# A change to a kernel

A Trainium2 kernel in Tile. Each change is traced through the code before it is run; then its result is given, and at the end why.

## The inputs

The reference program's inputs, by name, type and shape:

~~~text
x: float32 [8, 512, 512]
ctx_2048: float32 [8, 64, 512]
mask_BxS2_bk0: bool [8, 64]
L0_ffn_w1: float32 [2048, 512]
L0_ffn_g1: float32 [512]
L0_ffn_w2: float32 [2048, 512]
L0_ffn_g2: float32 [512]
L0_ffn_w3: float32 [512, 2048]
L0_ffn_g3: float32 [2048]
~~~

## The kernel

This version passes the check below. Parts that the changes do not touch are left out, as marked.

~~~python
from contextlib import ExitStack
import concourse.bass as bass
import concourse.tile as tile
from concourse import mybir
from concourse._compat import with_exitstack
from concourse.masks import make_identity
F32 = mybir.dt.float32
F16 = mybir.dt.float16
I32 = mybir.dt.int32
I16 = mybir.dt.int16
U8 = mybir.dt.uint8
AF = mybir.ActivationFunctionType
ALU = mybir.AluOpType
AX = mybir.AxisListType
P = 128
LN_EPS = 1e-5
EPS = 1e-8
NEG = -1e30
LN2 = 0.6931471805599453
PE, DVE, ACT, POOL, DMA = "PE", "DVE", "ACT", "POOL", "DMA"
class Buffer:
    def __init__(self, plan, pool, tag, shape, dtype, bufs, name, bound):
        self.make = lambda: pool.tile(shape, dtype, tag=tag, name=name, bufs=bufs)
        self.ap, self.name = None, name
        self.tag = tag if bound else None
        if bound:
            plan.slots[tag] = bufs
        self.writes, self.reads = [], []
        self.ops = []
    def __call__(self):
        if self.ap is None:
            self.ap = self.make()
        return self.ap
class Plan:
    SLOT, PATIENCE, IN_FLIGHT = 200, 100, 8
    LANDS, TABLE, COOLS, WARMS = 910, 1283, 1500, 3000
    LOOSE = {"mm"}
    PRICE = {PE: 0, DVE: 4, ACT: 2, POOL: 1, DMA: 0}
    LAGS = {
        PE: {PE: 3, DVE: 200, ACT: 200, POOL: 200, DMA: 150},
        DVE: {PE: 176, DVE: 127, ACT: 160, POOL: 155, DMA: 150},
        ACT: {PE: 180, DVE: 110, ACT: 143, POOL: 130, DMA: 150},
        POOL: {PE: 150, DVE: 74, ACT: 61, POOL: 88, DMA: 100},
        DMA: {PE: 35, DVE: 0, ACT: 0, POOL: 0, DMA: 100},
    }
    def __init__(self):
        self.ops, self.slots, self.buffers = [], {}, []
    def buffer(self, pool, tag, shape, dtype, bufs, name, bound=True):
        b = Buffer(self, pool, tag, shape, dtype, bufs, name, bound)
        self.buffers.append(b)
        return b
    def op(self, engine, cost, run, writes, reads, table=None, other=()):
        me = len(self.ops)
        deps = set()
        pair = lambda x: x if isinstance(x, tuple) else (x, None)
        meets = lambda a, b: a is None or b is None or a == b
        for b, part in map(pair, reads):
            deps.update(o for q, o in b.writes if meets(part, q))
            b.reads.append((part, me))
            b.ops.append(me)
        for b, part in map(pair, writes):
            deps.update(o for q, o in b.writes + b.reads if meets(part, q) and o != me)
            b.writes.append((part, me))
            b.ops.append(me)
        tiles = {id(b): b for b, _ in map(pair, [*writes, *reads])}.values()
        self.ops.append(Op([(engine, cost, run), *other], deps, [b for b in tiles if b.tag], table))
        for d in deps:
            self.ops[d].users.append(me)
        return me
    def forward(self, weight):
        ops = self.ops
        rank = [0] * len(ops)
        for n, o in enumerate(sorted(range(len(ops)), key=lambda o: (weight[o], o))):
            rank[o] = n
        left = [len(o.deps) for o in ops]
        turns = {t: [] for t in self.slots}
        for n, b in enumerate(self.buffers):
            if b.tag and b.ops:
                turns[b.tag].append((min(rank[o] for o in b.ops), n, id(b)))
        turns = {t: [i for _, _, i in sorted(l)] for t, l in turns.items()}
        taken = dict.fromkeys(turns, 0)
        run = Schedule(self)
        open_ops = {}
        def opens(i):
            open_ops[i] = [run.ready(i, way) for way in range(len(ops[i].ways))]
        def claim(i):
            at, seen = 0, {}
            for b in ops[i].tiles:
                if id(b) in run.from_:
                    at = max(at, run.from_[id(b)])
                    continue
                n = seen[b.tag] = seen.get(b.tag, -1) + 1
                got = run.vacant(b.tag)
                if len(got) <= n:
                    return None
                if turns[b.tag][taken[b.tag] + n] != id(b):
                    if b.tag not in self.LOOSE or len(got) < 2:
                        return None
                at = max(at, got[n][0] + self.SLOT)
            best = None
            for way, ready in enumerate(open_ops[i]):
                engine, cost, _ = ops[i].ways[way]
                start = max(at, ready, run.free[engine])
                if engine == DMA:
                    start = max(start, run.may_issue())
                    cost = cost[0]
                price = start + cost * (1 + self.PRICE[engine])
                if best is None or price < best[0]:
                    best = price, start, way
            return best[1], i, best[2]
        for i, n in enumerate(left):
            if n == 0:
                opens(i)
        for _ in ops:
            can = [c for i in open_ops if (c := claim(i))]
            first = min(can)
            engine = ops[first[1]].ways[first[2]][0]
            _, i, way = min(
                (c for c in can
                 if ops[c[1]].ways[c[2]][0] == engine and c[0] <= first[0] + self.PATIENCE),
                key=lambda c: rank[c[1]],
            )
            run.add(i, way)
            for b in ops[i].tiles:
                t = turns[b.tag]
# ... lines 126 to 132 left out
        return run
    def replay(self, sequence, ways):
        run = Schedule(self)
        for i in sequence:
            if not run.add(i, ways[i]):
                return None
        return run
    def backward(self, run):
        ops = self.ops
        heirs = {id(run.before[id(b)]): b for b in self.buffers if run.before.get(id(b))}
        top = max(run.ends)
        late = [0] * len(ops)
        busy = {e: [] for e in (PE, DVE, ACT, POOL, DMA, None)}
        def latest(engine, at, cost):
            k = 0
            for k, (begin, end) in enumerate([*busy[engine], (-1e9, -1e9)]):
                if begin >= at:
                    continue
                if end <= at - cost:
                    break
                at = min(at, begin)
            busy[engine].insert(k, (at - cost, at))
            return at - cost
        for i in sorted(range(len(ops)), key=lambda i: (-run.starts[i], -i)):
            engine, cost, _ = ops[i].ways[run.ways[i]]
            at = top
            for u in ops[i].users:
                at = min(at, late[u] - self.LAGS[engine][ops[u].ways[run.ways[u]][0]])
            for b in ops[i].tiles:
                if id(b) in heirs:
                    at = min(at, min(late[u] for u in heirs[id(b)].ops) - self.SLOT)
            if engine == DMA:
                issue, gap, move = cost
                at = latest(None, at - self.LANDS, move) - gap
                late[i] = latest(DMA, at, issue)
            else:
                late[i] = latest(engine, at, run.ends[i] - run.begins[i])
        return late
    def order(self):
        weight = list(range(len(self.ops)))
        best = None
        for turn in range(TURNS):
            run = self.forward(weight)
            weight = late = self.backward(run)
            log = [max(run.ends)]
            while run:
                if best is None or max(run.ends) < max(best.ends):
                    best = run
                elif len(log) > 3:
                    break
                run = self.replay(sorted(range(len(late)), key=lambda o: (late[o], o)), run.ways)
                if run:
                    late = self.backward(run)
                    log.append(max(run.ends))
            if DEBUG:
                print("round", turn, log)
        self.plan = best.ways, best.starts, best.ends, best
        return sorted(range(len(self.ops)), key=lambda o: (best.starts[o], o)), best.ways
class Schedule:
    def __init__(self, plan):
        self.plan = plan
        n = len(plan.ops)
        self.ways, self.begins, self.starts, self.ends = ([None] * n for _ in range(4))
        self.free = dict.fromkeys((PE, DVE, ACT, POOL, DMA), 0)
        self.landing, self.wires, self.table, self.cold = [], 0, None, plan.WARMS
        self.slots = {t: [None] * k for t, k in plan.slots.items()}
        self.todo = {id(b): len(set(b.ops)) for b in plan.buffers}
        self.from_, self.until, self.before = {}, {}, {}
    def vacant(self, tag):
        return sorted(
            (self.until[id(b)] if b else 0, k)
            for k, b in enumerate(self.slots[tag]) if b is None or self.todo[id(b)] == 0
        )
    def ready(self, i, way):
        ops, engine = self.plan.ops, self.plan.ops[i].ways[way][0]
        lags = self.plan.LAGS
        return max(
            (self.ends[d] + lags[ops[d].ways[self.ways[d]][0]][engine] for d in ops[i].deps),
            default=0,
        )
    def may_issue(self):
        n = self.plan.IN_FLIGHT
        return self.landing[-n] if len(self.landing) >= n else 0
    def add(self, i, way):
        plan = self.plan
        o = plan.ops[i]
        engine, cost, _ = o.ways[way]
        at = max(self.free[engine], self.ready(i, way))
        for b in o.tiles:
            if id(b) not in self.from_:
                got = self.vacant(b.tag)
                if not got:
                    return False
                until, k = got[0]
                self.before[id(b)] = self.slots[b.tag][k]
                self.slots[b.tag][k] = b
                self.from_[id(b)] = until + plan.SLOT
            at = max(at, self.from_[id(b)])
        if engine == DMA:
            at = max(at, self.may_issue())
        begin = at
        if engine == DMA:
            self.free[DMA] = at + cost[0]
            self.wires = max(self.wires, self.free[DMA] + cost[1]) + cost[2]
            end = self.wires + plan.LANDS
            self.landing.append(end)
        else:
            if engine == ACT and o.table and o.table != self.table:
                at += plan.TABLE if self.table else 0
                self.table = o.table
            if engine == PE:
                if at - self.free[PE] > plan.COOLS:
                    self.cold = at + plan.WARMS
                if at < self.cold:
                    cost = min(2 * cost, cost + self.cold - at)
            end = self.free[engine] = at + cost
        self.ways[i], self.begins[i], self.starts[i], self.ends[i] = way, begin, at, end
        for b in o.tiles:
            self.todo[id(b)] -= 1
            self.until[id(b)] = max(self.until.get(id(b), 0), end)
        return True
class Op:
    def __init__(self, ways, deps, tiles, table):
        self.ways, self.deps, self.tiles, self.table, self.users = ways, deps, tiles, table, []
TURNS = 12
@with_exitstack
def kernel_body(
    ctx: ExitStack,
    tc: tile.TileContext,
    x: bass.AP,
    mem: bass.AP,
# ... lines 264 to 271 left out
):
    nc = tc.nc
    B, S, D = x.shape
    M = mem.shape[1]
    H = w1.shape[0]
    NC = S // P
    ND = D // P
    NH = H // P
    HC = 512
    HW = 1024
    NW = H // HW
    NK = 4
    const = ctx.enter_context(tc.tile_pool(name="const", bufs=1))
    big = ctx.enter_context(tc.tile_pool(name="big", bufs=9))
    small = ctx.enter_context(tc.tile_pool(name="small", bufs=6))
    fp = ctx.enter_context(tc.tile_pool(name="fp", bufs=2))
    att = ctx.enter_context(tc.tile_pool(name="att", bufs=2))
    ps_mm = ctx.enter_context(tc.tile_pool(name="ps_mm", bufs=3, space=bass.MemoryType.PSUM))
    ps_o = ctx.enter_context(tc.tile_pool(name="ps_o", bufs=1, space=bass.MemoryType.PSUM))
    ps_a = ctx.enter_context(tc.tile_pool(name="ps_a", bufs=1, space=bass.MemoryType.PSUM))
    V, A, G, T, Q = nc.vector, nc.scalar, nc.gpsimd, nc.tensor, nc.sync
    plan = Plan()
    op = plan.op
    def fixed(name, shape, dtype=F32):
        return plan.buffer(const, name, shape, dtype, 1, name, bound=False)
    def few(name, n, key, dtype=F32, bufs=6):
        return plan.buffer(small, name, [P, n], dtype, bufs, f"{name}_{key}", bound=False)
    def bcast(ap, shape):
        return ap.rearrange("p (n o) -> p n o", o=1).broadcast_to(shape)
    def tiny(run, writes, reads, pool=True):
        op(DVE, 70, lambda: run(V), writes, reads,
           other=[(POOL, 170, lambda: run(G))] if pool else ())
    ident, ident_h = fixed("ident", [P, P]), fixed("ident_h", [P, P], F16)
    mean_w, ones = fixed("mean_w", [P, P]), fixed("ones", [1, P])
    neg_half = fixed("neg_half", [P, NC])
    means = fixed("means", [P, 3])
    alpha = fixed("alpha", [P, 3])
# ... lines 309 to 311 left out
    g_bc, g3_bc = fixed("g_bc", [P, 2, D]), fixed("g3_bc", [P, H])
    w1T = fixed("w1T", [P, ND, H], F16)
    w2T = fixed("w2T", [P, NK, HC // P * ND, P], F16)
    w3T = fixed("w3T", [P, NH, D], F16)
    def constants():
        op(POOL, 400, lambda: make_identity(nc, ident()), [ident], [])
        op(POOL, 1040,
           lambda: G.dma_start(
               mask_u8().rearrange("p b m -> p (b m)"),
               mask.rearrange("b m -> (b m)").partition_broadcast(P)),
           [mask_u8], [])
        op(DVE, 150, lambda: V.memset(mean_w(), 1.0 / (H * D)), [mean_w], [])
        op(DVE, 150, lambda: V.memset(ones(), 1.0), [ones], [])
        op(DVE, 20, lambda: V.memset(neg_half(), -0.5), [neg_half], [])
        op(DVE, 140, lambda: V.tensor_copy(ident_h(), ident()), [ident_h], [ident])
    def masks():
        keep = plan.buffer(att, "t", [P, B, M], F32, 2, "keep")
        op(DVE, 335, lambda: V.tensor_copy(keep(), mask_u8()), [keep], [mask_u8])
        op(DVE, 335,
           lambda: V.tensor_scalar(mask_bias(), keep(), -NEG, NEG, ALU.mult, ALU.add),
           [mask_bias], [keep])
        op(DVE, 602, lambda: V.tensor_reduce(valid(), keep(), AX.X, ALU.max), [valid], [keep])
    def rsqrt(dst, src, n, writes, reads):
        op(POOL, 300 + 165 * n,
           lambda: G.tensor_tensor(dst(), src(), neg_half()[:, :n], ALU.pow),
           writes, [*reads, neg_half])
    def flip(dst, src, dst_of, src_of, n, rows, name, on_pe):
        if not on_pe:
            op(DMA, (1244, 6, 900 * n * rows // 1024),
               lambda: Q.dma_start_transpose(dst_of(), src_of()), [dst], src if isinstance(src, list) else [src])
            return
        pt = plan.buffer(ps_mm, "mm", [P, n, rows], F16, 3, f"pt_{name}")
        def turn():
            for i in range(n):
                T.transpose(
                    pt()[:, i, :], src_of()[:, i * P : (i + 1) * P], ident_h()[:rows, :rows]
                )
        op(PE, 107 * n, turn, [pt], [*(src if isinstance(src, list) else [src]), ident_h])
        op(DVE, 62 + n * rows * 11 // 21, lambda: V.tensor_copy(dst_of(), pt()), [dst], [pt],
           other=[(ACT, 60 + n * rows * 5 // 6, lambda: A.copy(dst_of(), pt()))])
    raw = {}
    def load_w(i):
        w = (w1, w2, w3)[i]
        def load(k):
            t = raw[i, k]
            if i < 2:
                rows = w[k * (H // NK) : (k + 1) * (H // NK), :]
                Q.dma_start(
                    t().rearrange("p (j d) -> p j d", d=D), rows.rearrange("(j p) d -> p j d", p=P)
                )
            else:
                Q.dma_start(t(), w[k * P : (k + 1) * P, :])
        for k in range(NK):
            raw[i, k] = plan.buffer(big, "big", [P, H], F32, 9, f"raw_{i}_{k}")
            op(DMA, (475, 650, 2913), lambda k=k: load(k), [raw[i, k]], [])
    stat = {}
    def measure_w(i):
        part = few("part", NK, i)
        for k in range(NK):
            t = raw[i, k]
            size = lambda k=k: w3T()[:, NK * k : NK * (k + 1), :].rearrange("p n d -> p (n d)")
            op(ACT, 1893,
               lambda k=k, t=t, size=size: A.activation(
                   size(), t(), AF.Abs, accum_out=part()[:, k : k + 1]),
               [(part, k), (w3T, (k,))], [t],
               other=[(DVE, 2202,
                       lambda k=k, t=t: V.tensor_reduce(
                           part()[:, k : k + 1], t(), AX.X, ALU.add,
                           apply_absolute_value=True))])
            yield
        ws = few("ws", 2, i)
        total, inverse = lambda: ws()[:, 0:1], lambda: ws()[:, 1:2]
        op(DVE, 73, lambda: V.tensor_reduce(total(), part(), AX.X, ALU.add), [(ws, 0)], [part])
        pm = plan.buffer(ps_o, "o", [P, 1], F32, 1, f"pm_{i}")
        op(PE, 250, lambda: T.matmul(pm(), mean_w(), total(), start=True, stop=True),
           [pm], [mean_w, (ws, 0)])
        op(DVE, 70, lambda: V.tensor_scalar(inverse(), pm(), EPS, None, ALU.add), [(ws, 1)], [pm])
        op(DVE, 75, lambda: V.reciprocal(inverse(), inverse()), [(ws, 1)], [])
        op(DVE, 70, lambda: V.tensor_copy(means()[:, i : i + 1], pm()), [(means, i)], [pm])
        stat[i] = ws
        yield
    def quantise_w(i):
        ws = stat[i]
        for k in range(NK):
            t = raw[i, k]
            if i == 1:
                q = lambda k=k: w3T()[:, NK * k : NK * (k + 1), :].rearrange("p n d -> p (n d)")
                place = (w3T, (k,))
            else:
                q = place = plan.buffer(fp, "hT", [P, H], F16, 3, f"tq_{i}_{k}")
            op(ACT, 1893,
               lambda t=t, q=q: A.activation(
                   q().bitcast(I16), t(), AF.Tanh, scale=ws()[:, 1:2]),
               [place], [t, (ws, 1)])
            op(DVE, 602, lambda q=q: V.tensor_copy(q(), q().bitcast(I16)), [place], [],
               other=[(POOL, 1950,
                       lambda q=q: G.tensor_scalar(
                           q(), q().bitcast(I16), 1.0, 0.0, ALU.mult, ALU.add))])
            if i == 1:
                op(DMA, (2140, 6, 1800),
                   lambda k=k, q=q: Q.dma_start_transpose(w2T()[:, k, :, :], q()),
                   [(w2T, k)], [place])
            elif i == 0:
                pt = plan.buffer(ps_mm, "mm", [P, ND, NK, P], F16, 3, f"pw_{i}_{k}")
                def turn(q=q, pt=pt):
                    for d in range(ND):
                        for j in range(NK):
                            at = j * D + d * P
                            T.transpose(pt()[:, d, j, :], q()[:, at : at + P], ident_h())
                op(PE, 900, turn, [pt], [place, ident_h])
                to = lambda k=k: w1T()[:, :, k * HC : (k + 1) * HC]
                from_ = lambda pt=pt: pt().rearrange("p d j h -> p d (j h)")
                op(DVE, 1131, lambda to=to, from_=from_: V.tensor_copy(to(), from_()),
                   [(w1T, k)], [pt],
                   other=[(ACT, 1770, lambda to=to, from_=from_: A.copy(to(), from_()))])
            else:
                op(DMA, (2140, 6, 1800),
                   lambda k=k, q=q: Q.dma_start_transpose(w3T()[:, :, k * P : (k + 1) * P], q()),
                   [(w3T, k), *((w3T, (j,)) for j in range(NK))], [place])
            yield
    def arctanh(first, last):
        w = last - first
        f = few("at_f", 24, first, bufs=2)
        n = few("at_n", 4, first, I32, bufs=2)
        s = lambda: means()[:, first:last]
        c = lambda k: f()[:, k * w : (k + 1) * w]
        i = lambda k: n()[:, k * w : (k + 1) * w]
        DEN, Y, RD, KF, MP, U, LOW, HIGH, U2, SER, RT = range(11)
        given = [(means, k) for k in range(first, last)]
        def v(run, reads=(), pool=True):
            if pool:
                tiny(run, [f, n], list(reads))
            else:
                op(DVE, 75, lambda: run(V), [f, n], list(reads))
        v(lambda e: e.tensor_scalar(c(DEN), s(), -1.0, 1.0, ALU.mult, ALU.add), given)
        op(POOL, 300 + 165 * w,
           lambda: G.tensor_tensor(c(RT), c(DEN), neg_half()[:, :w], ALU.pow), [f], [neg_half])
        v(lambda e: e.reciprocal(c(RD), c(DEN)), pool=False)
        v(lambda e: e.scalar_tensor_tensor(c(Y), s(), 1.0, c(RD), ALU.add, ALU.mult), given, pool=False)
        y = lambda: c(Y).bitcast(I32)
        v(lambda e: e.tensor_scalar(i(0), y(), 23, None, ALU.logical_shift_right), pool=False)
        v(lambda e: e.tensor_scalar(
            i(1), y(), 0x7FFFFF, 0x3F800000, ALU.bitwise_and, ALU.bitwise_or), pool=False)
        v(lambda e: e.tensor_copy(c(KF), i(0)), pool=False)
        v(lambda e: e.tensor_scalar(c(KF), c(KF), -127.0, 0.5 * LN2, ALU.add, ALU.mult))
        m = lambda: i(1).bitcast(F32)
        v(lambda e: e.tensor_scalar(c(MP), m(), 1.0, 1.0, ALU.mult, ALU.add))
        v(lambda e: e.reciprocal(c(MP), c(MP)), pool=False)
        v(lambda e: e.scalar_tensor_tensor(c(U), m(), -1.0, c(MP), ALU.add, ALU.mult), pool=False)
        v(lambda e: e.tensor_scalar(c(LOW), s(), 0.25, None, ALU.is_lt), given, pool=False)
        v(lambda e: e.tensor_scalar(c(HIGH), s(), 0.25, None, ALU.is_ge), given, pool=False)
        v(lambda e: e.tensor_tensor(c(KF), c(KF), c(HIGH), ALU.mult))
        v(lambda e: e.tensor_tensor(c(U), c(U), c(HIGH), ALU.mult))
        v(lambda e: e.tensor_tensor(c(LOW), c(LOW), s(), ALU.mult), given)
        v(lambda e: e.tensor_tensor(c(U), c(U), c(LOW), ALU.add))
        v(lambda e: e.tensor_tensor(c(U2), c(U), c(U), ALU.mult))
        v(lambda e: e.tensor_scalar(c(SER), c(U2), 1.0 / 15, 0.0, ALU.mult, ALU.add))
        for k in (13, 11, 9, 7, 5, 3):
            v(lambda e, k=k: e.scalar_tensor_tensor(
                c(SER), c(SER), 1.0 / k, c(U2), ALU.add, ALU.mult), pool=False)
        v(lambda e: e.scalar_tensor_tensor(c(SER), c(SER), 1.0, c(U), ALU.add, ALU.mult), pool=False)
        v(lambda e: e.tensor_tensor(c(SER), c(SER), c(KF), ALU.add))
        v(lambda e: e.scalar_tensor_tensor(c(SER), c(RT), 0.0, c(SER), ALU.mult, ALU.add), pool=False)
        tiny(lambda e: e.tensor_scalar(
                 alpha()[:, first:last], c(SER), 1.0 / 127, 0.0, ALU.mult, ALU.add),
             [(alpha, k) for k in range(first, last)], [f])
    xs, mts, att_state = {}, {}, {}
    def load_x(b):
        mt = plan.buffer(att, "mem", [P, D], F32, 2, f"mem_{b}")
        for half in range(2):
            op(DMA, (650, 650, 364),
               lambda half=half: Q.dma_start(mt()[half * M : (half + 1) * M, :], mem[b]),
               [(mt, half)], [])
        xt = plan.buffer(big, "big", [P, NC, D], F32, 9, f"x_{b}")
        view = x[b].rearrange("(p c) d -> p c d", c=NC)
        n = 2 if b == 0 else NC
        for c in range(0, NC, n):
            op(DMA, (475, 650, 2913 * n // NC),
               lambda c=c: Q.dma_start(xt()[:, c : c + n, :], view[:, c : c + n, :]),
               [(xt, c + i) for i in range(n)], [])
        mts[b], xs[b] = mt, xt
# ... lines 493 to 540 left out
        at = lambda k: mv()[:, (2 + k) * n : (3 + k) * n]
# ... lines 542 to 576 left out
            def score(c=c, xT=xT):
                for k in range(2 * ND):
                    T.matmul(
                        psc()[:, c, :, :].rearrange("p s m -> p (s m)"),
                        xT()[:, k, :],
                        mT().rearrange("p (s d) m -> p d s m", s=2)[:, k % ND, :, :],
                        start=(k == 0), stop=(k == 2 * ND - 1),
                    )
# ... lines 585 to 587 left out
        part, cost = lambda: sc()[:, lo:hi, :], 62 + 67 * n
# ... lines 589 to 614 left out
        def run():
            for b in batches:
                A.activation(post_state[b][0]()[:, lo:hi, :], att_state[b][4]()[:, lo:hi, :], AF.Exp)
# ... lines 618 to 621 left out
        ms, _, f, _, _, mx = att_state[b]
# ... lines 623 to 625 left out
        rs, part = lambda: mx()[:, NC + lo : NC + hi], lambda: pr()[:, lo:hi, :]
# ... lines 627 to 644 left out
            def read(c=c, po=po):
                for i in range(2):
                    for s in range(2):
                        T.matmul(
                            po()[:, i, :], pT()[:, c + i, :], ms()[:, s, :],
                            start=(s == 0), stop=(s == 1),
                        )
# ... lines 652 to 664 left out
    ready = {}
    def quantise_x(b):
        xt, xf = xs[b], x_sum[b]
        for tiles in ((0,), (1,), (2, 3)) if b == 0 else ((0, 1), (2, 3)):
# ... lines 669 to 672 left out
            RR, AM, QS, FAC = range(4)
# ... lines 674 to 680 left out
            for i, c in enumerate(tiles):
# ... lines 682 to 705 left out
                yield
            tiny(lambda e, rr=rr, ss=ss: e.tensor_scalar(
                     rr(), ss(), (1 + EPS) / D, LN_EPS * EPS, ALU.mult, ALU.add), [(f, RR)], [ss])
            rsqrt(rr, rr, n, [(f, RR)], [])
            ams = [(f, (AM, i)) for i in range(n)]
            rb = lambda rr=rr, n=n: bcast(rr(), [P, n, 2])
            if n == 1:
                flat = lambda am=am: am().rearrange("p i g -> p (i g)")
                op(DVE, 130,
                   lambda flat=flat, rr=rr: V.tensor_scalar(
                       flat(), flat(), rr(), 1e-4, ALU.mult, ALU.max), ams, [(f, RR)])
            else:
                op(DVE, 73, lambda am=am, rb=rb: V.tensor_tensor(am(), am(), rb(), ALU.mult),
                   ams, [(f, RR)])
                op(DVE, 71, lambda am=am: V.tensor_scalar(am(), am(), 1e-4, None, ALU.max), ams, [])
            op(DVE, 94, lambda am=am, qs=qs: V.reciprocal(qs(), am()), [(f, QS)], ams)
            op(DVE, 73,
               lambda qs=qs, rb=rb: V.scalar_tensor_tensor(
                   qs(), qs(), 127.0, rb(), ALU.mult, ALU.mult), [(f, QS)], [(f, RR)])
            op(DVE, 73,
               lambda am=am, fac=fac, n=n: V.tensor_tensor(
                   fac(), am(),
                   alpha()[:, 0:2].rearrange("p (o n) -> p o n", o=1).broadcast_to([P, n, 2]),
                   ALU.mult),
               [(f, FAC)], [*ams, (alpha, 0), (alpha, 1)])
            yield
            for i, c in enumerate(tiles):
                z = zs[i]
                ints = lambda z=z: z().rearrange("p g d -> p (g d)").bitcast(I16)[:, : 2 * D]
                zq = lambda ints=ints: ints().bitcast(F16)
                for g in range(2):
                    way = lambda i=i, g=g, z=z, qs=qs, ints=ints: (
                        ints()[:, g * D : (g + 1) * D], z()[:, g, :], qs()[:, i, g : g + 1])
                    by_act = lambda to, from_, by: A.activation(to, from_, AF.Copy, scale=by)
                    by_pool = lambda to, from_, by: G.tensor_scalar(
                        to, from_, by, 1.0, ALU.mult, ALU.mult)
                    op(ACT, 613, lambda way=way: by_act(*way()), [z], [(f, QS)],
                       other=[(POOL, 671, lambda way=way: by_pool(*way()))])
                op(DVE, 335, lambda ints=ints, zq=zq: V.tensor_copy(zq(), ints()), [z], [],
                   other=[(POOL, 1014,
                           lambda ints=ints, zq=zq: G.tensor_scalar(
                               zq(), ints(), 1.0, 0.0, ALU.mult, ALU.add))])
                zT = plan.buffer(fp, "zT", [P, 2 * ND, P], F16, 5, f"zT_{b}_{c}")
                flip(zT, z, zT, zq, 2 * ND, P, f"z_{b}_{c}", b == 0)
                ready[b, c] = (zT, (f, FAC), lambda i=i, fac=fac: fac()[:, i, :])
                yield
    pending = []
    def start_down():
        b, c, hT, f = pending.pop(0)
        po = plan.buffer(ps_o, "o", [P, D], F32, 1, f"pd_{b}_{c}")
        return b, c, hT, f, po
    def down_quarter(state, q):
        b, c, hT, f, po = state
        def run():
            for n in range(q * NH // 4, (q + 1) * NH // 4):
                T.matmul(
                    po(), hT()[:, n * P : (n + 1) * P], w3T()[:, n, :],
                    start=(n == 0), stop=(n == NH - 1),
                )
        op(PE, 864, run, [po], [(hT, q // 2), w3T])
        if q < 3:
            return
        xt = xs[b]
        op(DVE, 663,
           lambda: V.scalar_tensor_tensor(
               xt()[:, c, :], po(), f()[:, 6:7], xt()[:, c, :], ALU.mult, ALU.add),
           [(xt, c)], [po, (f, 6)])
        view = out[b].rearrange("(p c) d -> p c d", c=NC)
        if b == B - 1:
            op(DMA, (475, 650, 730), lambda: Q.dma_start(view[:, c, :], xt()[:, c, :]), [], [(xt, c)])
        elif c == NC - 1:
            op(DMA, (475, 650, 2913), lambda: Q.dma_start(view, xt()), [], [xt])
    def up(b, c, between):
        zT, factors, fac = ready.pop((b, c))
        u = f"{b}_{c}"
        h = plan.buffer(big, "big", [P, H], F32, 9, f"h_{u}")
        f = few("hf", 7, u, bufs=8)
        col = lambda k: f()[:, k : k + 1]
        def linear(g, j):
            ps = plan.buffer(ps_mm, "mm", [P, HW], F32, 3, f"p{g}_{u}_{j}")
            wT = (w1T, w2T)[g]
            def weight(d, k):
                if g == 0:
                    return wT()[:, d, k * HC : (k + 1) * HC]
                return wT()[:, k, :, :].rearrange("p (r n) t -> p n r t", n=ND)[:, d, :, :]
            def run():
                for d in range(ND):
                    for k in range(HW // HC):
                        T.matmul(
                            ps()[:, k * HC : (k + 1) * HC], zT()[:, g * ND + d, :],
                            weight(d, j * HW // HC + k), start=(d == 0), stop=(d == ND - 1),
                        )
            op(PE, 1730, run, [ps], [zT, (wT, 2 * j), (wT, 2 * j + 1)])
            return ps
        cols = lambda j: h()[:, j * HW : (j + 1) * HW]
        def gate(j, pa):
            op(ACT, 998,
               lambda: A.activation(cols(j), pa(), AF.Silu, scale=fac()[:, 0:1]),
               [(h, j)], [pa, factors], table="silu")
        def combine(j, pb):
            op(DVE, 1196,
               lambda: V.scalar_tensor_tensor(
                   cols(j), pb(), fac()[:, 1:2], cols(j), ALU.mult, ALU.mult),
               [(h, j)], [pb, factors])
            sq = plan.buffer(fp, "sq", [P, HW], F16, 1, f"sq_{u}_{j}")
            op(ACT, 1040,
               lambda: A.activation(
                   sq(), cols(j), AF.Square, scale=float(H) ** -0.5, accum_out=col(j)),
               [sq, (f, j)], [(h, j)])
            gain = lambda e: e.tensor_tensor(
                cols(j), cols(j), g3_bc()[:, j * HW : (j + 1) * HW], ALU.mult)
            op(POOL, 2303, lambda: gain(G), [(h, j)], [g3_bc],
               other=[(DVE, 1135, lambda: gain(V))])
        for j in range(NW):
            gate(j, linear(0, j))
            between(2 * j)
            combine(j, linear(1, j))
            between(2 * j + 1)
        tiny(lambda e: e.scalar_tensor_tensor(col(3), col(0), EPS, col(1), ALU.add, ALU.add),
             [(f, 3)], [(f, 0), (f, 1)], pool=False)
        rsqrt(lambda: col(3), lambda: col(3), 1, [(f, 3)], [])
        op(DVE, 2202,
           lambda: V.tensor_reduce(col(2), h(), AX.X, ALU.max, apply_absolute_value=True),
           [(f, 2)], [h])
        op(DVE, 129, lambda: V.tensor_scalar(col(4), col(2), col(3), 1e-4, ALU.mult, ALU.max),
           [(f, 4)], [(f, 2), (f, 3)])
        op(DVE, 75, lambda: V.reciprocal(col(5), col(4)), [(f, 5)], [(f, 4)])
        op(DVE, 70,
           lambda: V.scalar_tensor_tensor(col(5), col(5), 127.0, col(3), ALU.mult, ALU.mult),
           [(f, 5)], [(f, 3)])
        op(POOL, 150, lambda: G.tensor_tensor(col(6), col(4), alpha()[:, 2:3], ALU.mult),
           [(f, 6)], [(f, 4), (alpha, 2)])
        hi = lambda: h().bitcast(I16)[:, :H]
        hq = lambda: hi().bitcast(F16)
        op(ACT, 1893, lambda: A.activation(hi(), h(), AF.Copy, scale=col(5)), [h], [(f, 5)])
        op(DVE, 602, lambda: V.tensor_copy(hq(), hi()), [h], [])
        hT = plan.buffer(fp, "hT", [P, H], F16, 3, f"hT_{u}")
# ... lines 843 to 848 left out
        pending.append((b, c, hT, f))
    def whole(*steps):
        for s in steps:
            for _ in s:
                pass
# ... lines 854 to 856 left out
    load_w(0)
    for g, src in enumerate((g1, g2)):
        op(DMA, (475, 650, 730), lambda g=g, src=src: Q.dma_start(g_bc()[:, g, :], src.partition_broadcast(P)),
           [(g_bc, g)], [])
    for tiles in (range(0, 2), range(2, 4)):
        whole(pre(0, tiles), expo(0, tiles=tiles), post(0, tiles))
    whole(measure_w(0), quantise_w(0))
    load_w(1)
    op(DMA, (475, 650, 2913), lambda: Q.dma_start(g3_bc(), g3.partition_broadcast(P)), [g3_bc], [])
    arctanh(0, 1)
    whole(measure_w(1))
    arctanh(1, 2)
    whole(quantise_x(0))
    whole(quantise_w(1))
    load_w(2)
    load_x(1)
    def once(f, *a):
        f(*a)
        yield
    STEPS = {"measure_w": NK + 1, "quantise_w": NK, "pre": 8, "expo": 1, "post": 3, "half": 5, "once": 1}
    jobs = []
    def job(first, last, *gens):
        def chain():
            for g in gens:
                yield from g
        jobs.append([first, last, sum(STEPS[g.__name__] for g in gens), chain()])
    def during(b):
        t = 4 * NC * b
# ... lines 885 to 912 left out
    def half(z):
        for _ in range(5):
            yield next(z, None)
    LAG = 3
# ... lines 917 to 921 left out
            def between(q):
                nonlocal quarters
                if state is not None:
                    down_quarter(state, q)
                for j in jobs:
                    first, last, left, gen = j
                    if first <= quarters <= last:
                        n = -(-left // (last - quarters + 1))
                        for _ in range(n):
                            next(gen)
                        j[2] -= n
                        if quarters == last:
                            assert next(gen, None) is None
                quarters += 1
# ... lines 936 to 940 left out
    order, ways = plan.order()
# ... lines 942 to 946 left out
DEBUG = None
_INS = [
# ... lines 949 to 951 left out
_OUTS = [((8, 512, 512), "float32")]
def kernel(**inputs):
# ... lines 954 to 960 left out
    for name in _INS:
        a = _np.ascontiguousarray(inputs[name])
        arrays[f"in_{name}_dram"] = a
        args.append(nc.dram_tensor(f"in_{name}_dram", a.shape, _mybir.dt.from_np(a.dtype), kind="ExternalInput").ap())
    for i, (shape, dtype) in enumerate(_OUTS):
        dt = _mybir.dt.from_np(_np.dtype(dtype))
        args.append(nc.dram_tensor(f"out_{i}_dram", shape, dt, kind="ExternalOutput").ap())
# ... lines 968 to 972 left out
~~~

## The check

Each version is built for the chip and then run in the instruction-level simulator with its race detector on. The run must end, and the outputs must be finite and agree with the reference within bounds. A version can fail by a data race, a semaphore race, a deadlock, NaN or inf, wrong values, a read of memory that it has not written, or a refusal by the build. The simulator fills memory that was never written with NaN and refuses most reads of bytes that still belong to an earlier tile. Tile gives a tile its slot at its first write; tiles of one tag take their slots in the order in which the code first writes them, while other ready work may be reordered; a deadlock over slots is found when the kernel is built.

## Change 1, to the kernel above

~~~diff
--- before.py
+++ after.py
@@ -34,6 +34,8 @@
 class Plan:
     SLOT, PATIENCE, IN_FLIGHT = 200, 100, 8
     LANDS, TABLE, COOLS, WARMS = 910, 1283, 1500, 3000
+    TURNS = 6
+    MOVES = ()
     LOOSE = {"mm"}
     PRICE = {PE: 0, DVE: 4, ACT: 2, POOL: 1, DMA: 0}
     LAGS = {
@@ -47,6 +49,11 @@
         self.ops, self.slots, self.buffers = [], {}, []
     def buffer(self, pool, tag, shape, dtype, bufs, name, bound=True):
         b = Buffer(self, pool, tag, shape, dtype, bufs, name, bound)
+        self.buffers.append(b)
+        return b
+    def view(self, make, name):
+        b = Buffer(self, None, None, None, None, 1, name, False)
+        b.make = make
         self.buffers.append(b)
         return b
     def op(self, engine, cost, run, writes, reads, table=None, other=()):
@@ -67,7 +74,7 @@
         for d in deps:
             self.ops[d].users.append(me)
         return me
-    def forward(self, weight):
+    def forward(self, weight, bias):
         ops = self.ops
         rank = [0] * len(ops)
         for n, o in enumerate(sorted(range(len(ops)), key=lambda o: (weight[o], o))):
@@ -104,7 +111,7 @@
                 if engine == DMA:
                     start = max(start, run.may_issue())
                     cost = cost[0]
-                price = start + cost * (1 + self.PRICE[engine])
+                price = start + cost * (1 + self.PRICE[engine]) + bias[i][way]
                 if best is None or price < best[0]:
                     best = price, start, way
             return best[1], i, best[2]
@@ -168,26 +175,57 @@
             else:
                 late[i] = latest(engine, at, run.ends[i] - run.begins[i])
         return late
+    def attempt(self, weight, bias):
+        run = self.forward(weight, bias)
+        late = self.backward(run)
+        best, best_late = run, late
+        for n in range(12):
+            run = self.replay(sorted(range(len(late)), key=lambda o: (late[o], o)), run.ways)
+            if not run:
+                break
+            late = self.backward(run)
+            if max(run.ends) < max(best.ends):
+                best, best_late = run, late
+            elif n > 1:
+                break
+        return best, best_late
     def order(self):
         weight = list(range(len(self.ops)))
+        bias = [[0] * len(o.ways) for o in self.ops]
         best = None
-        for turn in range(TURNS):
-            run = self.forward(weight)
-            weight = late = self.backward(run)
-            log = [max(run.ends)]
-            while run:
-                if best is None or max(run.ends) < max(best.ends):
-                    best = run
-                elif len(log) > 3:
-                    break
-                run = self.replay(sorted(range(len(late)), key=lambda o: (late[o], o)), run.ways)
-                if run:
-                    late = self.backward(run)
-                    log.append(max(run.ends))
-            if DEBUG:
-                print("round", turn, log)
-        self.plan = best.ways, best.starts, best.ends, best
-        return sorted(range(len(self.ops)), key=lambda o: (best.starts[o], o)), best.ways
+        for turn in range(self.TURNS):
+            run, weight = self.attempt(weight, bias)
+            if best is None or max(run.ends) < max(best[0].ends):
+                best = run, weight
+        run, weight = best
+        for seed in self.MOVES:
+            self.shake(seed, weight, bias)
+            run, weight = self.attempt(weight, bias)
+        self.plan = run.ways, run.starts, run.ends, run
+        return sorted(range(len(self.ops)), key=lambda o: (run.starts[o], o)), run.ways
+    def shake(self, seed, weight, bias):
+        def rnd(n):
+            nonlocal seed
+            seed = (seed * 1103515245 + 12345) & 0x7FFFFFFF
+            return (seed >> 8) % n
+        rnd(2), rnd(2)
+        kind = rnd(4)
+        if kind == 2:
+            n, first = 1 + rnd(1 << 1 + rnd(7)), rnd(len(weight))
+            by = (rnd(81) - 40) * (50 << rnd(5))
+            for i in range(first, min(len(weight), first + n)):
+                weight[i] += by
+            return
+        width = 5000 + rnd(80) * 1000
+        first, most = rnd(470) * 1000 - width, 200 << rnd(6)
+        for i, w in enumerate(weight):
+            if first <= w < first + width:
+                if kind < 2:
+                    weight[i] += rnd(2 * most + 1) - most
+                elif len(bias[i]) > 1:
+                    for k in range(len(bias[i])):
+                        if rnd(8) == 0:
+                            bias[i][k] = rnd(2 * most + 1) - most
 class Schedule:
     def __init__(self, plan):
         self.plan = plan
@@ -254,7 +292,7 @@
 class Op:
     def __init__(self, ways, deps, tiles, table):
         self.ways, self.deps, self.tiles, self.table, self.users = ways, deps, tiles, table, []
-TURNS = 12
+AHEAD = 2
 @with_exitstack
 def kernel_body(
     ctx: ExitStack,
@@ -362,23 +400,37 @@
             else:
                 Q.dma_start(t(), w[k * P : (k + 1) * P, :])
         for k in range(NK):
-            raw[i, k] = plan.buffer(big, "big", [P, H], F32, 9, f"raw_{i}_{k}")
+            if i == 1 and k < NK // 2:
+                raw[i, k] = plan.view(
+                    lambda k=k: w3T()[:, NH // 2 * k : NH // 2 * (k + 1), :]
+                    .rearrange("p n d -> p (n d)").bitcast(F32), f"raw_{i}_{k}")
+            else:
+                raw[i, k] = plan.buffer(big, "big", [P, H], F32, 9, f"raw_{i}_{k}")
             op(DMA, (475, 650, 2913), lambda k=k: load(k), [raw[i, k]], [])
     stat = {}
     def measure_w(i):
-        part = few("part", NK, i)
-        for k in range(NK):
-            t = raw[i, k]
-            size = lambda k=k: w3T()[:, NK * k : NK * (k + 1), :].rearrange("p n d -> p (n d)")
-            op(ACT, 1893,
-               lambda k=k, t=t, size=size: A.activation(
-                   size(), t(), AF.Abs, accum_out=part()[:, k : k + 1]),
-               [(part, k), (w3T, (k,))], [t],
-               other=[(DVE, 2202,
-                       lambda k=k, t=t: V.tensor_reduce(
-                           part()[:, k : k + 1], t(), AX.X, ALU.add,
+        pieces = [(k, 0, H) for k in range(NK - 1)] + [
+            (NK - 1, at, at + H // 2) for at in range(0, H, H // 2)]
+        part = few("part", NK + 1, i)
+        before = [raw[1, k] for k in range(NK // 2)] if i == 2 else []
+        for n, (k, first, last) in enumerate(pieces):
+            t = lambda k=k, first=first, last=last: raw[i, k]()[:, first:last]
+            if i < 2:
+                size = lambda k=k: w2T()[:, k, :, :].rearrange("p r t -> p (r t)")
+                place = (w2T, k)
+            else:
+                size = lambda k=k: w3T()[:, NK * k : NK * (k + 1), :].rearrange("p n d -> p (n d)")
+                place = (w3T, (k,))
+            op(ACT, 150 + (last - first) * 5 // 6,
+               lambda n=n, t=t, size=size, first=first, last=last: A.activation(
+                   size()[:, first:last], t(), AF.Abs, accum_out=part()[:, n : n + 1]),
+               [(part, n), place, *before], [raw[i, k]],
+               other=[(DVE, 68 + (last - first) * 25 // 24,
+                       lambda n=n, t=t: V.tensor_reduce(
+                           part()[:, n : n + 1], t(), AX.X, ALU.add,
                            apply_absolute_value=True))])
-            yield
+            if n < NK:
+                yield
         ws = few("ws", 2, i)
         total, inverse = lambda: ws()[:, 0:1], lambda: ws()[:, 1:2]
         op(DVE, 73, lambda: V.tensor_reduce(total(), part(), AX.X, ALU.add), [(ws, 0)], [part])
@@ -394,11 +446,7 @@
         ws = stat[i]
         for k in range(NK):
             t = raw[i, k]
-            if i == 1:
-                q = lambda k=k: w3T()[:, NK * k : NK * (k + 1), :].rearrange("p n d -> p (n d)")
-                place = (w3T, (k,))
-            else:
-                q = place = plan.buffer(fp, "hT", [P, H], F16, 3, f"tq_{i}_{k}")
+            q = place = plan.buffer(fp, "hT", [P, H], F16, 3, f"tq_{i}_{k}")
             op(ACT, 1893,
                lambda t=t, q=q: A.activation(
                    q().bitcast(I16), t(), AF.Tanh, scale=ws()[:, 1:2]),
@@ -427,7 +475,8 @@
             else:
                 op(DMA, (2140, 6, 1800),
                    lambda k=k, q=q: Q.dma_start_transpose(w3T()[:, :, k * P : (k + 1) * P], q()),
-                   [(w3T, k), *((w3T, (j,)) for j in range(NK))], [place])
+                   [(w3T, k), *((w3T, (j,)) for j in range(NK)),
+                    *(raw[1, j] for j in range(NK // 2))], [place])
             yield
     def arctanh(first, last):
         w = last - first
@@ -775,52 +824,64 @@
             op(DMA, (475, 650, 730), lambda: Q.dma_start(view[:, c, :], xt()[:, c, :]), [], [(xt, c)])
         elif c == NC - 1:
             op(DMA, (475, 650, 2913), lambda: Q.dma_start(view, xt()), [], [xt])
+    begun = {}
+    def linear(b, c, g, j):
+        zT = ready[b, c][0]
+        ps = plan.buffer(ps_mm, "mm", [P, HW], F32, 3, f"p{g}_{b}_{c}_{j}")
+        wT = (w1T, w2T)[g]
+        def weight(d, k):
+            if g == 0:
+                return wT()[:, d, k * HC : (k + 1) * HC]
+            return wT()[:, k, :, :].rearrange("p (r n) t -> p n r t", n=ND)[:, d, :, :]
+        def run():
+            for d in range(ND):
+                for k in range(HW // HC):
+                    T.matmul(
+                        ps()[:, k * HC : (k + 1) * HC], zT()[:, g * ND + d, :],
+                        weight(d, j * HW // HC + k), start=(d == 0), stop=(d == ND - 1),
+                    )
+        op(PE, 1730, run, [ps], [zT, (wT, 2 * j), (wT, 2 * j + 1)])
+        return ps
+    def gate(b, c, j):
+        if j == 0:
+            begun[b, c] = plan.buffer(big, "big", [P, H], F32, 9, f"h_{b}_{c}")
+        h = begun[b, c]
+        _, factors, fac = ready[b, c]
+        ps = linear(b, c, 0, j)
+        op(ACT, 998,
+           lambda: A.activation(
+               h()[:, j * HW : (j + 1) * HW], ps(), AF.Silu, scale=fac()[:, 0:1]),
+           [(h, j)], [ps, factors], table="silu")
     def up(b, c, between):
-        zT, factors, fac = ready.pop((b, c))
+        _, factors, fac = ready[b, c]
         u = f"{b}_{c}"
-        h = plan.buffer(big, "big", [P, H], F32, 9, f"h_{u}")
         f = few("hf", 7, u, bufs=8)
         col = lambda k: f()[:, k : k + 1]
-        def linear(g, j):
-            ps = plan.buffer(ps_mm, "mm", [P, HW], F32, 3, f"p{g}_{u}_{j}")
-            wT = (w1T, w2T)[g]
-            def weight(d, k):
-                if g == 0:
-                    return wT()[:, d, k * HC : (k + 1) * HC]
-                return wT()[:, k, :, :].rearrange("p (r n) t -> p n r t", n=ND)[:, d, :, :]
-            def run():
-                for d in range(ND):
-                    for k in range(HW // HC):
-                        T.matmul(
-                            ps()[:, k * HC : (k + 1) * HC], zT()[:, g * ND + d, :],
-                            weight(d, j * HW // HC + k), start=(d == 0), stop=(d == ND - 1),
-                        )
-            op(PE, 1730, run, [ps], [zT, (wT, 2 * j), (wT, 2 * j + 1)])
-            return ps
-        cols = lambda j: h()[:, j * HW : (j + 1) * HW]
-        def gate(j, pa):
-            op(ACT, 998,
-               lambda: A.activation(cols(j), pa(), AF.Silu, scale=fac()[:, 0:1]),
-               [(h, j)], [pa, factors], table="silu")
-        def combine(j, pb):
+        ahead = (b, c) in begun
+        def combine(j):
+            h = begun[b, c]
+            cols = lambda: h()[:, j * HW : (j + 1) * HW]
+            ps = linear(b, c, 1, j)
             op(DVE, 1196,
                lambda: V.scalar_tensor_tensor(
-                   cols(j), pb(), fac()[:, 1:2], cols(j), ALU.mult, ALU.mult),
-               [(h, j)], [pb, factors])
+                   cols(), ps(), fac()[:, 1:2], cols(), ALU.mult, ALU.mult),
+               [(h, j)], [ps, factors])
             sq = plan.buffer(fp, "sq", [P, HW], F16, 1, f"sq_{u}_{j}")
             op(ACT, 1040,
                lambda: A.activation(
-                   sq(), cols(j), AF.Square, scale=float(H) ** -0.5, accum_out=col(j)),
+                   sq(), cols(), AF.Square, scale=float(H) ** -0.5, accum_out=col(j)),
                [sq, (f, j)], [(h, j)])
             gain = lambda e: e.tensor_tensor(
-                cols(j), cols(j), g3_bc()[:, j * HW : (j + 1) * HW], ALU.mult)
+                cols(), cols(), g3_bc()[:, j * HW : (j + 1) * HW], ALU.mult)
             op(POOL, 2303, lambda: gain(G), [(h, j)], [g3_bc],
                other=[(DVE, 1135, lambda: gain(V))])
         for j in range(NW):
-            gate(j, linear(0, j))
+            if not ahead:
+                gate(b, c, j)
             between(2 * j)
-            combine(j, linear(1, j))
+            combine(j)
             between(2 * j + 1)
+        h = begun[b, c]
         tiny(lambda e: e.scalar_tensor_tensor(col(3), col(0), EPS, col(1), ALU.add, ALU.add),
              [(f, 3)], [(f, 0), (f, 1)], pool=False)
         rsqrt(lambda: col(3), lambda: col(3), 1, [(f, 3)], [])
@@ -864,9 +925,12 @@
     load_w(1)
     op(DMA, (475, 650, 2913), lambda: Q.dma_start(g3_bc(), g3.partition_broadcast(P)), [g3_bc], [])
     arctanh(0, 1)
+    whole(quantise_x(0))
     whole(measure_w(1))
+    for c in range(AHEAD):
+        for j in range(NW):
+            gate(0, c, j)
     arctanh(1, 2)
-    whole(quantise_x(0))
     whole(quantise_w(1))
     load_w(2)
     load_x(1)
~~~

### Trace

1. Hunks in order.
   - `Plan` constants: `TURNS = 6`, `MOVES = ()`.
   - `view`: an unbound `Buffer` whose `make` is supplied; no pool, no tag.
   - `forward(weight, bias)`: the price gains `bias[i][way]`.
   - `attempt`, `order`, `shake`: the search for an order is rewritten.
   - Global `TURNS` becomes `AHEAD = 2`.
   - `load_w`: raw[1,0] and raw[1,1] become F32 views of `w3T`; the others stay in tag "big" (9 slots).
   - `measure_w`: five pieces, `part` has NK+1 columns, scratch is `w2T` for i<2 and `w3T` for i=2.
   - `quantise_w`: w2 also goes through tag "hT" (3 slots); the w3 transposes also list raw[1,0..1] as written.
   - `linear` and `gate` move out of `up`; `begun` holds h tiles, and `ready` is indexed rather than popped.
   - Main sequence: `quantise_x(0)` moves before `measure_w(1)`; four `gate(0, c, j)` calls precede `arctanh(1, 2)`.

2. Search code. `self.TURNS` is 6, so `best` is set on the first turn. `bias` has one entry per way and stays 0, since `MOVES` is empty and `shake` never runs. `attempt` replays up to 12 times and leaves the loop on a false result. The order returned is sorted by `run.starts`, as before. An earlier start for a dependent op is impossible, because `ready` takes the producer's end plus a non-negative lag. This part keeps the recorded dependencies; it can change the order and the engines chosen.

3. View geometry. With H = 2048 and D = 512, NH = 16 and ND = 4. `w3T` is [128, 16, 512] F16, 16384 bytes per partition. View k covers rows 8k to 8k+7: 8 × 512 = 4096 halves, 8192 bytes, 2048 F32. That equals [P, H]. k=0 takes bytes 0 to 8191, k=1 takes 8192 to 16383. The load's `"p (j d) -> p j d"` splits 2048 into 4 × 512, so both sides match.

4. Can the w3 work overwrite a view still in use? The plan sees the view and `w3T` as different buffers. The Abs pieces of `measure_w(2)` write `*before`, i.e. raw[1,0] and raw[1,1], so they follow all reads by `measure_w(1)` and the Tanh ops. If DVE is chosen instead, `w3T` is not touched. The transposes list `*(raw[1, j] for j in range(NK // 2))`. Both printed kinds of `w3T` writer are therefore behind the last view read. The down matmuls read all of `w3T`, after every transpose. Closed for the printed lines.

5. `measure_w` loop. `pieces` is (0,0,2048), (1,0,2048), (2,0,2048), (3,0,1024), (3,1024,2048). n runs 0 to 4 and fills all five columns of `part`; the sum then reads five written columns. Yields: n = 0, 1, 2, 3 give four, the end gives a fifth, matching `NK + 1` in `STEPS`. The scratch for i<2 is `w2T[:, k]`, 16 × 128 = 2048 halves, listed as (w2T, k). The real transposes of `quantise_w(1)` write (w2T, k) later in call order, and the `linear` reads for g = 1 come after them.

6. Slots. "big" in call order holds x_0 (1), raw_0 (4), raw_1_2 and raw_1_3 (2), h_0_0 and h_0_1 (2): 9 of 9. raw_2_0..3 follow, taking slots of raw_0, whose last reader is the Tanh in `quantise_w(0)`, an op already queued and not dependent on h. x_1 takes a slot of raw_1, freed by `quantise_w(1)`. No cycle appears. For "hT", the tq_1 tiles have readers immediately behind them.

7. Gates ahead. `gate(0, 0, 0)` needs `ready[0, 0]`, which `quantise_x(0)` sets, and (w1T, 0), (w1T, 1), written by `quantise_w(0)`. It reads `fac()[:, 0:1]`. `begun` is filled at j = 0 before j = 1 uses it. In `up`, `ahead` is True for c = 0, 1 of batch 0, and False for the rest, where `gate` makes the tile before `combine` looks it up. Who writes `fac`, and from what, now that the call is earlier?

8. The `fac` op in `quantise_x` multiplies `am()` by `alpha()[:, 0:2]` broadcast to [P, n, 2] and lists (alpha, 0) and (alpha, 1) as reads. The writers of `alpha` are the last `tiny` of `arctanh(first, last)`: `alpha()[:, first:last]`. `arctanh(0, 1)` writes column 0 and `arctanh(1, 2)` writes column 1. The printed `constants` does not touch `alpha`.
   - Before: arctanh(0,1), measure_w(1), arctanh(1,2), quantise_x(0). Both columns are written first.
   - After: arctanh(0,1), quantise_x(0), measure_w(1), four gates, arctanh(1,2). Column 1 has no writer when the read is recorded.

9. Could the planner put the column-1 write first anyway? In `op`, a read collects `b.writes` existing at that moment; for (alpha, 1) there are none. When `arctanh(1, 2)` later records its write, `deps.update(o for q, o in b.writes + b.reads ...)` adds the four batch-0 tiles' `fac` readers as predecessors. The write is thus forced behind all those reads on every schedule. Tile also takes the emitted order as the meaning, so it guards the write after the read and cannot supply the value.

10. Could a left-out line write column 1? Parts of `quantise_x`, `pre` and `post` are left out, but the diff alters none of them and the printed `alpha` writer is `arctanh` alone. Nothing printed initialises the column, and `alpha` is a one-slot tile in `const`.

11. Consequence. Column 1 still holds the simulator's NaN fill. For tile c = 0, `fac()[:, :, 1]` = am × NaN = NaN on all 128 partitions. The ahead gates use column 0 and stay finite. `combine` uses `fac()[:, 1:2]` as its multiplier, so h becomes NaN, then its max.

12. Weighing. The views over `w3T` are the riskiest-looking addition, and `*before` with the extended transpose write list orders them. The moved `quantise_x(0)` reads `alpha[:, 1]` before its sole printed writer, on every schedule. The cause is an unwritten read; since such memory is filled with NaN rather than refused, the forecast is NaN at the `fac` product, with G as the neighbouring description.

Verdict before the run: it produces NaN or inf (chance of passing: 4 in 100).

### Result

The version read memory that it had not written, or went out of bounds.

~~~text
RuntimeError: Attempt to read data for sbuf tensor alpha_583 (id: 94) accessed memory that's partially uninitialized
~~~

## Trying a fix

Steps 8 to 10 found it. `alpha_583` is `alpha`, whose column 1 is unwritten at the batch-0 `fac` product: "partially uninitialized". Step 11's NaN became a refusal. The gates need column 0 only, so the repair must defer column 1's product past `arctanh(1, 2)`, keeping `quantise_x(0)` early.

~~~diff
--- before.py
+++ after.py
@@ -712,5 +712,5 @@
                  [(xf, NC + c), (xf, NC + c + 1)], [(xf, c), (xf, c + 1)])
             yield
-    ready = {}
+    ready, deferred = {}, []
     def quantise_x(b):
         xt, xf = xs[b], x_sum[b]
@@ -772,10 +772,15 @@
                lambda qs=qs, rb=rb: V.scalar_tensor_tensor(
                    qs(), qs(), 127.0, rb(), ALU.mult, ALU.mult), [(f, QS)], [(f, RR)])
-            op(DVE, 73,
-               lambda am=am, fac=fac, n=n: V.tensor_tensor(
-                   fac(), am(),
-                   alpha()[:, 0:2].rearrange("p (o n) -> p o n", o=1).broadcast_to([P, n, 2]),
-                   ALU.mult),
-               [(f, FAC)], [*ams, (alpha, 0), (alpha, 1)])
+            def factor(g, am=am, fac=fac, f=f, ams=ams):
+                op(DVE, 73,
+                   lambda: V.tensor_scalar(
+                       fac()[:, :, g : g + 1], am()[:, :, g : g + 1],
+                       alpha()[:, g : g + 1], None, ALU.mult),
+                   [(f, FAC)], [*ams, (alpha, g)])
+            factor(0)
+            if b == 0:
+                deferred.append(factor)
+            else:
+                factor(1)
             yield
             for i, c in enumerate(tiles):
@@ -932,4 +937,6 @@
             gate(0, c, j)
     arctanh(1, 2)
+    for factor in deferred:
+        factor(1)
     whole(quantise_w(1))
     load_w(2)
~~~

Column 0's product now depends on `arctanh(0, 1)` alone, and the three deferred batch-0 products are recorded after column 1's writer and before any `combine`. Sharing part `FAC` places them behind the early gates, which do not wait on them, so no cycle arises. Risks are the sliced operands of `tensor_scalar`, left-out lines that size or reuse the factor tile, and a second fault in the `w3T` views. A pass is more likely than not. Chance of passing: 80 in 100.

The patched version passed the check.

The run confirms that the patched version passes; it was not run on a chip. The patch cures the fault but orders more than needed: because `FAC` is shared, the plan also places `combine(0)` of tiles 0 and 1, which works on the first half of h, behind the early gate on the second half, which it does not need.

"depends on `arctanh(0, 1)` alone" is false: `*ams` is read too. "places them behind the early gates" holds for two of three; group `(2, 3)` has none.

## Why change 1 failed

The deciding rule, every byte written before it is read, comes from the message and the stated check. Before the change, both `arctanh` calls stood above `quantise_x(0)`, and that call order alone protected the read. A chip would be harmed (not run): by the code's order, `fac` column 1 would be scaled by leftover SBUF bytes, and `combine` multiplies by it.

The trace in hindsight. The cause was right, but the predicted manner of failure was not. Step 8 decided it, by setting the read of `alpha()[:, 0:2]` against the two `arctanh` calls.

Step 12 is false in "filled with NaN rather than refused": the simulator refused the read of `alpha` itself. Step 11's NaN in h was therefore never reached.

Step 10 rested partly on left-out lines, and the message, which names `alpha` but no column, settles that doubt together with the patch that passed: nothing unseen had filled the column. The `w3T` views of steps 3 and 4 also stand in the patched version, which passed, so no second fault showed.

To carry over. When a stage is moved ahead of one of several calls that each fill some columns of a shared tile, check every column its operands span against the writers already emitted, because a dependency tracker orders a later write behind the read instead of supplying the value.
